# A change to a kernel

A Trainium2 kernel in raw Bass. Each change is traced through the code before it is run; then its result is given, and at the end why.

## The inputs

The reference program's inputs, by name, type and shape:

~~~text
x: float32 [16, 128, 128]
cond_1024: float32 [16, 128]
L0_cond_Wx: float32 [128, 512]
L0_cond_Wh: float32 [128, 512]
L0_cond_b: float32 [512]
L0_attn_W_theta: float32 [32, 128]
L0_attn_W_phi: float32 [32, 128]
L0_attn_W_g: float32 [128, 128]
L0_cond2_Wx: float32 [128, 512]
L0_cond2_Wh: float32 [128, 512]
L0_cond2_b: float32 [512]
L0_ffn_W1: float32 [128, 512]
L0_ffn_b1: float32 [512]
L0_ffn_W2: float32 [512, 128]
L0_ffn_b2: float32 [128]
~~~

## The kernel

This version passes the check below. Lines that stand in the diff are not repeated here, as marked.

~~~python
import math
from contextlib import ExitStack
import concourse.bass as bass
from concourse import mybir
def build(nc, x, cond, l1_wx, l1_wh, l1_b, w_theta, w_phi, w_g,
          l2_wx, l2_wh, l2_b, f_w1, f_b1, f_w2, f_b2, out):
    f32 = mybir.dt.float32
    bf16 = mybir.dt.bfloat16
    f16 = mybir.dt.float16
    ALU = mybir.AluOpType
    ACT = mybir.ActivationFunctionType
    NB, T, D = x.shape
    H = D
    LAT = w_theta.shape[0]
    P = 128
    CH = P // NB
    NCH = T // CH
    ITER = NCH // 2
    STEPS = 2 * CH
    NJ = f_w1.shape[1] // P
    WARM1 = [2, 1, 1, 2, 2, 2, 2, 3]
    WARM2 = [1, 1, 0, 1, 1, 1, 1, 1]
    GI, GF, GO, GG = range(4)
    FIG = [GG, GF, GI]
    HS = 2.0 ** 14
    H_UNIT = 2.0 * HS
    SC_OUT = 1.0 / math.sqrt(D)
    ctx = ExitStack()
    with ctx:
        def sb(name, shape, dt=f32):
            return ctx.enter_context(nc.sbuf_tensor(name, shape, dt))
        def ps(name):
            return ctx.enter_context(nc.psum_tensor(name, [P, 512], f32))
        def sem(name):
# ... lines 35 to 41 stand in the diff
        wh = [sb(f"wh{n}", [P, 4 * H]) for n in (1, 2)]
        bias = [sb(f"bias{n}", [P, 4 * H]) for n in (1, 2)]
        cond_rows = sb("cond_rows", [NB, H])
        h0 = sb("h0", [P, NB])
        wh_parts = [sb(f"wh_parts{n}", [P, 3, 4 * H], bf16) for n in (1, 2)]
        wh_rest = [sb(f"wh_rest{n}", [P, 4 * H]) for n in (1, 2)]
        wtp = sb("wtp", [P, 2, D])
        wg_rows = sb("wg_rows", [P, D])
        proj = sb("proj", [P, 2, D])
        w1 = sb("w1", [P, NJ * P])
        w2 = sb("w2", [P, NJ, D])
        b1 = sb("b1", [P, NJ])
        b2 = sb("b2", [P, D])
        gates = sb("gates", [P, 2, 4 * NB])
        ogate = sb("ogate", [P, NB])
        ogate1 = sb("ogate1", [P, NB])
        h_hi = sb("h_hi", [P, STEPS, NB], f16)
        h_lo = sb("h_lo", [P, STEPS, NB], f16)
        prods = sb("prods", [P, 2 * NB])
        warm = sb("warm", [P, 1])
# ... lines 62 to 72 stand in the diff
        ob = [ps("ob0"), ps("ob1")]
        cell = ps("cell")
        bankU, bankV, bankY = ps("bankU"), ps("bankV"), ps("bankY")
        c_psum, tanhc = cell[:, 0:NB], cell[:, NB:2 * NB]
        s_id = sem("s_id")
        s_w2l = sem("s_w2l")
        s_x0 = sem("s_x0")
        rows_loaded = [sem("rows_loaded0"), sem("rows_loaded1")]
        x_tr = sem("x_tr")
        x_cp = sem("x_cp")
        cond_tr = sem("cond_tr")
        wtp_cleared = sem("wtp_cleared")
        bias1_cleared = sem("bias1_cleared")
        s_attn_w = sem("s_attn_w")
        proj_mm = sem("proj_mm")
        s_const = sem("s_const")
        wx_ready = sem("wx_ready")
        wh_ready = sem("wh_ready")
        bias_ready = sem("bias_ready")
        s_wx1 = sem("s_wx1")
        s_wh1 = sem("s_wh1")
        s_b1 = sem("s_b1")
# ... lines 95 to 101 stand in the diff
        tanh_done = [sem("tanh_done1"), sem("tanh_done2")]
        prod_done = [sem("prod_done1"), sem("prod_done2")]
        c_ready = [sem("c_ready1"), sem("c_ready2")]
        h_ready = [sem("h_ready1"), sem("h_ready2")]
        hi_ready = [sem("hi_ready1"), sem("hi_ready2")]
# ... lines 107 to 122 stand in the diff
        y_copied = sem("y_copied")
        y_stored = [sem("y_stored0"), sem("y_stored1")]
        block = ctx.enter_context(nc.Block())
        def gate_cols(g):
            return slice(g * H, (g + 1) * H)
        x_ctb = x.rearrange("b (c t) d -> c t b d", t=CH)
        out_tb = out.rearrange("b (c t) d -> c t b d", t=CH)
        def split_wh(eng, e, layer):
            done, w, parts, rest = s_part[layer], wh[layer], wh_parts[layer], wh_rest[layer]
            e.tensor_scalar(parts[:, 0, :], w[:], 1.0 / H_UNIT, None, ALU.mult).then_inc(done, 1)
            eng.wait_ge(done, 1)
            if layer == 0:
                e.scalar_tensor_tensor(out=rest[:], in0=w[:], scalar=1.0 / H_UNIT, in1=parts[:, 0, :],
                                       op0=ALU.mult, op1=ALU.subtract).then_inc(done, 1)
            else:
                e.tensor_scalar(rest[:], w[:], 1.0 / H_UNIT, None, ALU.mult).then_inc(done, 1)
                eng.wait_ge(done, 2)
                e.tensor_tensor(out=rest[:], in0=rest[:], in1=parts[:, 0, :], op=ALU.subtract).then_inc(done, 1)
            eng.wait_ge(done, 2 + layer)
            e.tensor_copy(parts[:, 1, :], rest[:]).then_inc(done, 1)
            eng.wait_ge(done, 3 + layer)
            e.tensor_tensor(out=parts[:, 2, :], in0=rest[:], in1=parts[:, 1, :], op=ALU.subtract).then_inc(done, 1)
        def start_h(layer):
            nc.vector.memset(h_hi[:, STEPS - 1, :], 0.0).then_inc(hi_ready[layer], 1)
            nc.vector.memset(h_lo[:, STEPS - 1, :], 0.0).then_inc(lo_ready[layer], 1)
            nc.vector.memset(gates[:, 0, 0:NB], 0.0)
        @block.sync
        def _(sp):
# ... lines 151 to 196 stand in the diff
            pool.wait_ge(s_id, 1)
            nc.gpsimd.affine_select(out=ident[:], in_=ident[:], compare_op=ALU.not_equal, fill=1.0, base=0,
                                    pattern=[[-1, P]], channel_multiplier=1).then_inc(s_id, 1)
            nc.gpsimd.memset(wtp[:], 0.0).then_inc(wtp_cleared, 1)
            pool.wait_ge(wtp_cleared, 1)
            pool.dma_start(wtp[0:LAT, 0, :], w_theta).then_inc(s_attn_w, 16)
            pool.dma_start(wtp[0:LAT, 1, :], w_phi).then_inc(s_attn_w, 16)
            pool.dma_start(wg_rows[:], w_g).then_inc(s_attn_w, 16)
            nc.gpsimd.memset(bias[1][:], 0.0).then_inc(s_setA, 1)
            pool.wait_ge(s_setA, 1)
            pool.dma_start(bias[1][0:1, :], l2_b.unsqueeze(0)).then_inc(s_w2l, 16)
            pool.dma_start(wx[1][:], l2_wx).then_inc(s_w2l, 16)
            pool.dma_start(wh[1][:], l2_wh).then_inc(s_w2l, 16)
            pool.dma_start(w1[:], f_w1).then_inc(s_w2l, 16)
# ... lines 211 to 223 stand in the diff
                if g == GO:
                    return ob[p][:, 0:P]
                return fig[p][:, 0:3 * P].rearrange("p (t g b) -> p t g b", g=3, b=NB)[:, :, FIG.index(g), :]
            def moving(tile, g):
                return tile if g == GO else tile.rearrange("p (t b) -> p t b", b=NB)
            def bias_gate(layer, p, g):
                return nc.tensor.matmul(gate_out(p, g), bias[layer][:, gate_cols(g)], moving(ones[:, :], g),
                                        start=g in (FIG[0], GO), stop=False, skip_group_check=True)
            def project_gate(layer, p, g, tile):
                return nc.tensor.matmul(gate_out(p, g), wx[layer][:, gate_cols(g)], moving(tile, g),
                                        start=False, stop=False, skip_group_check=True)
            def keep_warm(bank, n):
                for _ in range(n):
                    nc.tensor.matmul(bank[:, :], warm_w[:], warm_x[:], start=True, stop=True)
            def initial(layer):
                for g in FIG + [GO]:
                    dst = ob[0][:, 0:NB] if g == GO else fig[0][:, FIG.index(g) * NB:FIG.index(g) * NB + NB]
                    nc.tensor.matmul(dst, wh[layer][:, gate_cols(g)], h0[:], start=False, stop=True,
                                     skip_group_check=True)
            def step(layer, s, count):
                p, t = s // CH, s % CH
                def passes(h, gs):
                    for g in gs:
                        if g == GO:
                            dst = ob[p][:, NB * t:NB * t + NB]
                        else:
                            c0 = (3 * t + FIG.index(g)) * NB
                            dst = fig[p][:, c0:c0 + NB]
                        for part in range(3):
                            last = nc.tensor.matmul(dst, wh_parts[layer][:, part, gate_cols(g)],
                                                    h[:, (s - 1) % STEPS, :],
                                                    start=False, stop=True, skip_group_check=True)
                    return last
                pe.wait_ge(hi_ready[layer], count)
                passes(h_hi, FIG)
                pe.wait_ge(lo_ready[layer], count)
                passes(h_lo, FIG).then_inc(fig_ready[layer], 1)
                passes(h_hi, [GO])
                passes(h_lo, [GO]).then_inc(o_ready[layer], 1)
            pe.wait_ge(s_id, 2)
            pe.wait_ge(rows_loaded[0], 16)
# ... lines 265 to 287 stand in the diff
                    step(0, s, i * STEPS + (s + 1))
# ... lines 289 to 294 stand in the diff
                    if t == 3:
                        pe.wait_ge(x_cp, i * 2 + (p + 2))
                    if t in (3, 4, 5, 6):
# ... lines 298 to 348 stand in the diff
                                        w1[:, j * P:j * P + P],
                                        ring[:, CH * half:CH * half + CH, :].rearrange("p t b -> p (t b)"),
                                        start=True, stop=True)
# ... lines 352 to 392 stand in the diff
            for j in range(4):
                last = ffn_up(1, j)
            last.then_inc(u_ready, 1)
            for j in range(4):
                pe.wait_ge(relu_done, 4 * NCH + 1 + j)
                last = ffn_down(j)
            last.then_inc(y_ready, 1)
        @block.scalar
        def _(act):
            act.dma_start(wh[0][:], l1_wh).then_inc(s_wh1, 16)
            act.dma_start(wx[0][:], l1_wx).then_inc(s_wx1, 16)
            act.wait_ge(bias1_cleared, 1)
            act.dma_start(bias[0][0:1, :], l1_b.unsqueeze(0)).then_inc(s_b1, 16)
            act.wait_ge(s_id, 2)
            nc.scalar.activation(warm[:], ident[:, 0:1], ACT.Tanh)
            act.wait_ge(x_tr, 1)
            nc.scalar.copy(xT[:, 0, :], bankU[:, 0:P]).then_inc(x_cp, 1)
# ... lines 410 to 417 stand in the diff
                act.wait_ge(fig_ready[layer], n1)
                nc.scalar.activation(gates[:, s % 2, NB:4 * NB], fig[p][:, 3 * NB * t:3 * NB * (t + 1)],
                                     ACT.Tanh, scale=0.5).then_inc(gates_done[layer], 1)
                act.wait_ge(o_ready[layer], n1)
                nc.scalar.activation(ogate[:], ob[p][:, NB * t:NB * t + NB], ACT.Tanh,
                                     scale=0.5).then_inc(tanh_done[layer], 1)
                act.wait_ge(tanh_done[layer], n * 3 + 1)
                nc.scalar.activation(ogate1[:], ogate[:], ACT.Identity, bias=HS, scale=HS).then_inc(tanh_done[layer], 1)
# ... lines 426 to 431 stand in the diff
                    p, t = s // CH, s % CH
                    if t == 1:
                        c = act.snap(i * 2 + (p + 1))
# ... lines 435 to 446 stand in the diff
        @block.vector
# ... lines 448 to 467 stand in the diff
                dve.wait_ge(gates_done[layer], n1)
                nc.vector.scalar_tensor_tensor(out=prods[:], in0=gates[:, p, 2 * NB:4 * NB], scalar=1.0,
                                               in1=gates[:, p, 0:2 * NB], op0=ALU.add,
                                               op1=ALU.mult).then_inc(prod_done[layer], 1)
                dve.wait_ge(prod_done[layer], n1)
                nc.vector.scalar_tensor_tensor(out=c_psum, in0=prods[:, 0:NB], scalar=0.5,
                                               in1=prods[:, NB:2 * NB], op0=ALU.mult,
                                               op1=ALU.add).then_inc(c_ready[layer], 1)
                nc.vector.scalar_tensor_tensor(out=gates[:, 1 - p, 0:NB], in0=prods[:, 0:NB], scalar=0.5,
                                               in1=prods[:, NB:2 * NB], op0=ALU.mult,
                                               op1=ALU.add)
                dve.wait_ge(tanh_done[layer], n * 3 + 3)
                nc.vector.tensor_tensor(out=h_hi[:, s, :], in0=ogate1[:], in1=tanhc,
                                        op=ALU.mult).then_inc(hi_ready[layer], 1)
                nc.vector.tensor_tensor(out=ring[:, s, :], in0=ogate1[:], in1=tanhc,
                                        op=ALU.mult).then_inc(h_ready[layer], 1)
                dve.wait_ge(h_ready[layer], n1)
                nc.vector.tensor_tensor(out=h_lo[:, s, :], in0=ring[:, s, :], in1=h_hi[:, s, :],
                                        op=ALU.subtract).then_inc(lo_ready[layer], 1)
            with dve.Fori(0, ITER) as i:
                for s in range(STEPS):
                    step(0, s, i * STEPS + s)
                    p, t = s // CH, s % CH
                    if t == CH - 1:
                        c = dve.snap(i * 2 + p)
                        nc.vector.tensor_copy(hist[:, bass.ds(c, 1), :].rearrange("p c n -> p (c n)"),
                                              ring[:, CH * p:CH * p + CH, :].rearrange("p t b -> p (t b)")
# ... lines 495 to 521 stand in the diff
                                        b1[:, j:j + 1], 0.0, ALU.add, ALU.max).then_inc(relu_done, 1)
            with dve.Fori(0, ITER) as i:
                for s in range(STEPS):
                    p, t = s // CH, s % CH
                    step(1, s, i * STEPS + s)
                    c = i * 2 + p
                    if t == 2:
                        dve.wait_ge(u_ready, c + 1)
                        relu_block(0)
# ... lines 531 to 538 stand in the diff
                                                op=ALU.add).then_inc(y_copied, 1)
            for j in range(4):
                if j == 0:
                    dve.wait_ge(u_ready, NCH + 1)
                relu_block(j)
            dve.wait_ge(y_stored[1], 16 * ITER + 16)
            dve.wait_ge(y_ready, NCH + 1)
            nc.vector.tensor_tensor(out=y_sb[:, 1, :], in0=bankY[:, 0:D], in1=b2[:], op=ALU.add).then_inc(y_copied, 1)
_INS = ['x', 'cond_1024', 'L0_cond_Wx', 'L0_cond_Wh', 'L0_cond_b', 'L0_attn_W_theta', 'L0_attn_W_phi', 'L0_attn_W_g',
        'L0_cond2_Wx', 'L0_cond2_Wh', 'L0_cond2_b', 'L0_ffn_W1', 'L0_ffn_b1', 'L0_ffn_W2', 'L0_ffn_b2']
def kernel(**inputs):
    import numpy as _np
    import concourse.bacc as _bacc
    from concourse import mybir as _mybir
    from concourse.bass_utils import run_bass_kernel_spmd as _run
    nc = _bacc.Bacc("TRN2", target_bir_lowering=False, num_devices=1)
    arrays, args = {}, []
    for name in _INS:
        a = _np.ascontiguousarray(inputs[name])
        arrays[f"in_{name}_dram"] = a
        args.append(nc.dram_tensor(f"in_{name}_dram", a.shape, _mybir.dt.from_np(a.dtype), kind="ExternalInput").ap())
    x = inputs['x']
    out = nc.dram_tensor("out_0_dram", tuple(x.shape), _mybir.dt.float32, kind="ExternalOutput").ap()
    build(nc, *args, out)
    r = _run(nc, [arrays], core_ids=[0])
    return r.results[0]["out_0_dram"]
~~~

## The check

Each version is built for the chip and then run in the instruction-level simulator with its race detector on. The run must end, and the outputs must be finite and agree with the reference within bounds. A version can fail by a data race, a semaphore race, a deadlock, NaN or inf, wrong values, a read of memory that it has not written, or a refusal by the build. The simulator fills memory that was never written with NaN and refuses most reads of bytes that still belong to an earlier tile.

## Change 1, to the kernel above

~~~diff
--- before.py
+++ after.py
@@ -35,7 +35,7 @@
             return ctx.enter_context(nc.semaphore(name))
         x_rows = sb("x_rows", [P, 2, D])
         xT = sb("xT", [P, NCH + 1, P])
-        x2T = sb("x2T", [P, NCH + 1, P])
+        x2c = sb("x2c", [P, 2, P])
         ident = sb("ident", [P, P])
         ones = sb("ones", [P, P])
         wx = [sb(f"wx{n}", [P, 4 * H]) for n in (1, 2)]
@@ -62,11 +62,10 @@
         warm_w = sb("warm_w", [P, P], bf16)
         warm_x = sb("warm_x", [P, 512], bf16)
         ring = sb("ring", [P, STEPS, NB])
-        hist = sb("hist", [P, NCH, P])
-        hpg = sb("hpg", [P, 2, 2, 2 * D])
+        hist = sb("hist", [P, NCH + 1, P])
+        rows = sb("rows", [P, 2, 2 * D])
+        rows_t = sb("rows_t", [P, NB, 2 * D])
         pb = sb("pb", [P, NB, D])
-        xin = sb("xin", [P, 2, P])
-        xres = sb("xres", [P, 2, P])
         relu = sb("relu", [P, NJ, P])
         y_sb = sb("y_sb", [P, 2, D])
         fig = [ps("fig0"), ps("fig1")]
@@ -95,7 +94,7 @@
         s_setA = sem("s_setA")
         s_setB = sem("s_setB")
         h0_done = sem("h0_done")
-        proj_done = sem("proj_done")
+        bankY_read = sem("bankY_read")
         fig_ready = [sem("fig_ready1"), sem("fig_ready2")]
         o_ready = [sem("o_ready1"), sem("o_ready2")]
         gates_done = [sem("gates_done1"), sem("gates_done2")]
@@ -107,16 +106,13 @@
         lo_ready = [sem("lo_ready1"), sem("lo_ready2")]
         s_part = [sem("s_part1"), sem("s_part2")]
         hist_done = sem("hist_done")
-        a_mm1 = sem("a_mm1")
-        a_cp1 = sem("a_cp1")
-        a_mm2 = sem("a_mm2")
-        a_cp2 = sem("a_cp2")
-        a_mm3 = sem("a_mm3")
-        x2_first = sem("x2_first")
-        x2_done = sem("x2_done")
-        xin_loaded = [sem("xin_loaded0"), sem("xin_loaded1")]
-        xres_loaded = [sem("xres_loaded0"), sem("xres_loaded1")]
-        xp_done = sem("xp_done")
+        rows_ready = sem("rows_ready")
+        rows_moved = [sem("rows_moved0"), sem("rows_moved1")]
+        outer_ready = sem("outer_ready")
+        pb_act = sem("pb_act")
+        pb_dve = sem("pb_dve")
+        attn_ready = sem("attn_ready")
+        x2_ready = sem("x2_ready")
         u_ready = sem("u_ready")
         relu_done = sem("relu_done")
         y_ready = sem("y_ready")
@@ -151,46 +147,33 @@
             sp.dma_start(x_rows[:, 0, :], x_ctb[0]).then_inc(rows_loaded[0], 16)
             sp.dma_start(cond_rows[:], cond).then_inc(s_x0, 16)
             sp.dma_start(x_rows[:, 1, :], x_ctb[1]).then_inc(rows_loaded[1], 16)
-            with sp.Fori(0, ITER - 1) as i:
-                for p in range(2):
-                    c = sp.snap(i * 2 + (p + 2))
-                    sp.wait_ge(x_tr, i * 2 + (p + 1))
-                    sp.dma_start(x_rows[:, p, :], x_ctb[bass.ds(c, 1)].rearrange("o t b d -> (o t) b d")
-                                 ).then_inc(rows_loaded[p], 16)
-            sp.wait_ge(x_tr, NCH - 1)
-            sp.dma_start(x_rows[:, 0, :], x_ctb[NCH - 1]).then_inc(rows_loaded[0], 16)
-            sp.wait_ge(x2_done, NB // 4)
-            sp.wait_ge(s_setB, 1)
-            sp.dma_start(xres[:, 1, :], x2T[:, NCH, :]).then_inc(xres_loaded[1], 16)
+            sp.sem_inc(rows_moved[0], 32)
+            sp.sem_inc(rows_moved[1], 16)
+            def move_rows(c, slot):
+                sp.wait_ge(bankY_read, c + 3)
+                sp.dma_start(rows_t[c * CH:(c + 1) * CH, :, :], rows[:, slot, :]).then_inc(rows_moved[slot], 16)
+            for c in range(NCH):
+                if c < NCH - 1:
+                    sp.wait_ge(x_tr, c + 1)
+                    sp.dma_start(x_rows[:, c % 2, :], x_ctb[min(c + 2, NCH - 1)]).then_inc(rows_loaded[c % 2], 16)
+                if c >= 1:
+                    move_rows(c - 1, c % 2)
+            move_rows(NCH - 1, 0)
             sp.sem_inc(y_stored[0], 16)
             sp.sem_inc(y_stored[1], 32)
-            def bring(i, half):
-                c = i * 2 + half
-                if not (isinstance(c, int) and c == 0):
-                    sp.wait_ge(y_ready, c)
-                sp.dma_start(xres[:, half:half + 1, :], x2T[:, bass.ds(c, 1), :]).then_inc(xres_loaded[half], 16)
-                if not (isinstance(c, int) and c == 0):
-                    sp.wait_ge(xp_done, c)
-                sp.dma_start(xin[:, 1 - half:2 - half, :], x2T[:, bass.ds(c + 1, 1), :]).then_inc(xin_loaded[1 - half], 16)
-            def store(c, slot, count):
-                sp.wait_ge(y_copied, count + 1)
-                sp.dma_start(out_tb[c], y_sb[:, slot, :]).then_inc(y_stored[slot], 16)
-            bring(0, 0)
-            bring(0, 1)
-            store(0, 0, 2)
+            sp.wait_ge(y_copied, 3)
+            sp.dma_start(out_tb[0], y_sb[:, 0, :]).then_inc(y_stored[0], 16)
             with sp.Fori(1, ITER) as i:
-                bring(i, 0)
-                c1 = sp.snap(i * 2 - 1)
-                sp.wait_ge(y_copied, c1 + 3)
-                sp.dma_start(out_tb[bass.ds(c1, 1)].rearrange("o t b d -> (o t) b d"), y_sb[:, 1, :]).then_inc(y_stored[1], 16)
-                bring(i, 1)
-                c2 = sp.snap(i * 2)
-                sp.wait_ge(y_copied, c2 + 3)
-                sp.dma_start(out_tb[bass.ds(c2, 1)].rearrange("o t b d -> (o t) b d"), y_sb[:, 0, :]).then_inc(y_stored[0], 16)
-            store(NCH - 1, 1, NCH + 1)
+                for slot in (1, 0):
+                    c = sp.snap(i * 2 - slot)
+                    sp.wait_ge(y_copied, c + 3)
+                    sp.dma_start(out_tb[bass.ds(c, 1)].rearrange("o t b d -> (o t) b d"), y_sb[:, slot, :]
+                                 ).then_inc(y_stored[slot], 16)
+            sp.wait_ge(y_copied, NCH + 2)
+            sp.dma_start(out_tb[NCH - 1], y_sb[:, 1, :]).then_inc(y_stored[1], 16)
             for slot in range(2):
                 sp.wait_ge(y_stored[slot], 16 * (NCH // 2 + 1 + slot))
-        SETB = 1 + 3 + 1
+        SETB = 2 + 3 + 1
         @block.gpsimd
         def _(pool):
             nc.gpsimd.memset(ident[:], 0.0).then_inc(s_id, 1)
@@ -211,13 +194,17 @@
             pool.dma_start(w2[:], f_w2.rearrange("(j p) d -> p j d", p=P)).then_inc(s_w2l, 16)
             pool.dma_start(b1[:], f_b1.rearrange("(j p) -> p j", p=P), allow_slow_non_contiguous=True).then_inc(s_w2l, 16)
             pool.dma_start(b2[:], f_b2.unsqueeze(0).broadcast_to([P, D])).then_inc(s_w2l, 16)
-            nc.gpsimd.memset(x2T[:, NCH, :], 0.0).then_inc(s_setB, 1)
+            nc.gpsimd.memset(x2c[:, 1, :], 0.0).then_inc(s_setB, 1)
+            nc.gpsimd.memset(hist[:, NCH, :], 0.0).then_inc(s_setB, 1)
             pool.wait_ge(s_w2l, 112)
             for w in (wx[1], wh[1], bias[1]):
                 nc.gpsimd.tensor_scalar(w[:, gate_cols(GG)], w[:, gate_cols(GG)], 2.0, None, ALU.mult).then_inc(s_setB, 1)
             nc.gpsimd.tensor_scalar(w1[:], w1[:], 1.0 / H_UNIT, None, ALU.mult).then_inc(s_setB, 1)
             pool.wait_ge(s_setB, SETB)
             split_wh(pool, nc.gpsimd, 1)
+        OUTER_BANKS = [bankU, cell, bankV, bankY, fig[1]]
+        def pair_kept(q):
+            return (pb_act, pb_dve)[q % 2], q // 2 + 1
         @block.tensor
         def _(pe):
             def gate_out(p, g):
@@ -265,23 +252,25 @@
             nc.tensor.transpose(bankU[:, 0:P], x_rows[:, 0, :], ident[:]).then_inc(x_tr, 1)
             pe.wait_ge(s_x0, 16)
             nc.tensor.transpose(bankY[:, 0:NB], cond_rows[:], ident[0:NB, 0:NB]).then_inc(cond_tr, 1)
+            pe.wait_ge(s_const, 2)
+            keep_warm(bankV, 14)
             pe.wait_ge(bias_ready, 1)
-            pe.wait_ge(s_const, 1)
             for g in FIG + [GO]:
                 bias_gate(0, 0, g)
+            pe.wait_ge(h0_done, 1)
+            pe.wait_ge(wh_ready, 1)
+            initial(0)
             pe.wait_ge(x_cp, 1)
             pe.wait_ge(wx_ready, 1)
             for g in FIG + [GO]:
                 project_gate(0, 0, g, xT[:, 0, :])
-            pe.wait_ge(h0_done, 1)
-            pe.wait_ge(wh_ready, 1)
-            initial(0)
             pe.wait_ge(s_attn_w, 48)
-            nc.tensor.matmul(bankV[:, 0:P], wtp[:, 1, :], wtp[:, 0, :], start=True, stop=True)
-            nc.tensor.transpose(bankV[:, P:2 * P], wg_rows[:], ident[:]).then_inc(proj_mm, 1)
-            pe.wait_ge(proj_done, 1)
+            nc.tensor.matmul(bankY[:, 0:P], wtp[:, 1, :], wtp[:, 0, :], start=True, stop=True)
+            nc.tensor.transpose(bankY[:, P:2 * P], wg_rows[:], ident[:]).then_inc(proj_mm, 1)
             pe.wait_ge(s_part[0], 4)
-            pe.wait_ge(s_const, 2)
+            def row_products(half):
+                nc.tensor.matmul(bankY[:, 0:2 * D], ring[:, CH * half:CH * half + CH, :].rearrange("p t b -> p (t b)"),
+                                 proj[:].rearrange("p a n -> p (a n)"), start=True, stop=True).then_inc(rows_ready, 1)
             with pe.Fori(0, ITER) as i:
                 for s in range(STEPS):
                     p, t = s // CH, s % CH
@@ -289,6 +278,8 @@
                     if t == 0:
                         pe.wait_ge(rows_loaded[1 - p], i * 16 + 16 * (p + 1))
                         nc.tensor.transpose(bankU[:, 0:P], x_rows[:, 1 - p, :], ident[:]).then_inc(x_tr, 1)
+                        pe.wait_ge(bankY_read, i * 2 + (p + 1))
+                        row_products(1 - p)
                     if t in (1, 2):
                         for g in ((FIG[0], FIG[1]), (FIG[2], GO))[t - 1]:
                             bias_gate(0, 1 - p, g)
@@ -298,51 +289,42 @@
                         rhs = xT[:, bass.ds(i * 2 + (p + 1), 1), :].rearrange("p c n -> p (c n)")
                         project_gate(0, 1 - p, (FIG + [GO])[t - 3], rhs)
                     keep_warm(bankV, WARM1[t])
+            pe.wait_ge(h_ready[0], T)
+            pe.wait_ge(bankY_read, NCH + 1)
+            row_products(1)
             pe.wait_ge(s_setB, SETB)
             for g in FIG + [GO]:
                 bias_gate(1, 0, g)
             initial(1)
-            hist_b = hist[:].rearrange("p c (t b) -> p b (c t)", b=NB)
+            keep_warm(bankV, 4)
+            pe.wait_ge(bankY_read, NCH + 2)
             pe.wait_ge(hist_done, NCH)
-            def rows_pair(q):
+            pe.wait_ge(rows_moved[1], 16 * (ITER + 1))
+            pe.wait_ge(rows_moved[0], 16 * (ITER + 2))
+            def outer_pair(q):
+                if q >= len(OUTER_BANKS):
+                    pe.wait_ge(*pair_kept(q - len(OUTER_BANKS)))
+                for k in range(2):
+                    last = nc.tensor.matmul(OUTER_BANKS[q % len(OUTER_BANKS)][:, P * k:P * k + P],
+                                            rows_t[:, 2 * q + k, 0:D], rows_t[:, 2 * q + k, D:2 * D],
+                                            start=True, stop=True)
+                last.then_inc(outer_ready, 1)
+            def attend(bank, h, bs):
+                for b in bs:
+                    last = nc.tensor.matmul(bank.rearrange("p (t b) -> p b t", b=NB)[:, b, :], pb[:, b, :],
+                                            h.rearrange("p (t b) -> p b t", b=NB)[:, b, :], start=True, stop=True)
+                return last
+            PAIRS = NB // 2
+            for q in range(PAIRS + 2):
+                if q < PAIRS:
+                    outer_pair(q)
                 if q >= 2:
-                    pe.wait_ge(a_cp1, q - 1)
-                for k in range(2):
-                    last = nc.tensor.matmul((bankU, bankV)[q % 2][:, 256 * k:256 * k + 256],
-                                            hist_b[:, 2 * q + k, :], proj[:].rearrange("p a n -> p (a n)"),
-                                            start=True, stop=True)
-                last.then_inc(a_mm1, 1)
-            def outer_pair(q):
-                pe.wait_ge(a_cp1, q + 1)
-                if q >= 4 and q % 2 == 0:
-                    pe.wait_ge(a_cp2, q // 2 - 1)
-                for k in range(2):
-                    c0 = P * (2 * (q % 2) + k)
-                    last = nc.tensor.matmul((bankY, cell)[q // 2 % 2][:, c0:c0 + P], hpg[:, q % 2, k, 0:D],
-                                            hpg[:, q % 2, k, D:2 * D], start=True, stop=True)
-                last.then_inc(a_mm2, 1)
-            def out_quad(q):
-                pe.wait_ge(a_cp2, q + 1)
-                if q >= 2:
-                    pe.wait_ge(x2_done, q - 1)
-                for k in range(4):
-                    last = nc.tensor.matmul((fig[1], ob[1])[q % 2][:, P * k:P * k + P], pb[:, 4 * q + k, :],
-                                            hist_b[:, 4 * q + k, :], start=True, stop=True)
-                last.then_inc(a_mm3, 1)
-            PAIRS = NB // 2
-            rows_pair(0)
-            for q in range(1, PAIRS):
-                rows_pair(q)
-                outer_pair(q - 1)
-                if q % 2 == 0 and q >= 4:
-                    out_quad(q // 2 - 2)
-            out_quad(PAIRS // 2 - 2)
-            outer_pair(PAIRS - 1)
-            out_quad(PAIRS // 2 - 1)
-            pe.wait_ge(x2_first, NB // 4)
+                    pe.wait_ge(*pair_kept(q - 2))
+                    last = attend(ob[1][:, 0:P], hist[:, 0, :], (2 * q - 4, 2 * q - 3))
+            last.then_inc(attn_ready, 1)
+            pe.wait_ge(x2_ready, 1)
             for g in FIG + [GO]:
-                last = project_gate(1, 0, g, x2T[:, 0, :])
-            last.then_inc(xp_done, 1)
+                project_gate(1, 0, g, x2c[:, 0, :])
             pe.wait_ge(s_part[1], 5)
             def ffn_up(half, j):
                 return nc.tensor.matmul(bankU[:, P * j:P * j + P],
@@ -352,41 +334,40 @@
             def ffn_down(j):
                 return nc.tensor.matmul(bankY[:, 0:D], relu[:, j, :], w2[:, j, :], start=False, stop=(j == NJ - 1))
             def residual(half):
-                return nc.tensor.matmul(bankY[:, 0:D], xres[:, half, :], ident[:], start=True, stop=False)
+                return nc.tensor.matmul(bankY[:, 0:D], x2c[:, half, :], ident[:], start=True, stop=False)
             with pe.Fori(0, ITER) as i:
                 for s in range(STEPS):
                     p, t = s // CH, s % CH
                     step(1, s, i * STEPS + (s + 1))
                     c = i * 2 + p
                     if t == 0:
-                        for j in range(2):
-                            ffn_up(1 - p, j)
+                        ffn_up(1 - p, 0)
+                        ffn_up(1 - p, 1)
                     if t == 1:
-                        for j in range(2, 4):
-                            last = ffn_up(1 - p, j)
-                        last.then_inc(u_ready, 1)
-                    if t == 2:
-                        pe.wait_ge(xres_loaded[1 - p], i * 16 + 16)
+                        ffn_up(1 - p, 2)
+                        ffn_up(1 - p, 3).then_inc(u_ready, 1)
                         pe.wait_ge(y_copied, c + 1)
                         residual(1 - p)
+                    if t == 2:
+                        h = hist[:, bass.ds(i * 2 + (p + 1), 1), :].rearrange("p c n -> p (c n)")
+                        attend(ob[1 - p][:, P:2 * P], h, range(NB)).then_inc(attn_ready, 1)
+                    if t == 3:
+                        for g in FIG:
+                            bias_gate(1, 1 - p, g)
                     if t == 4:
-                        pe.wait_ge(relu_done, c * 4 + 2)
+                        pe.wait_ge(x2_ready, i * 2 + (p + 2))
+                        bias_gate(1, 1 - p, GO)
+                    if t == 5:
+                        pe.wait_ge(relu_done, c * 4 + 4)
                         ffn_down(0)
                         ffn_down(1)
-                    if t == 5:
-                        pe.wait_ge(relu_done, c * 4 + 4)
+                    if t == 6:
                         ffn_down(2)
                         ffn_down(3).then_inc(y_ready, 1)
-                    if t == 2:
-                        pe.wait_ge(xin_loaded[1 - p], i * 16 + 16)
-                    if t in (2, 3, 6, 7):
-                        g = {2: FIG[0], 3: FIG[1], 6: FIG[2], 7: GO}[t]
-                        bias_gate(1, 1 - p, g)
-                        last = project_gate(1, 1 - p, g, xin[:, 1 - p, :])
-                    if t == 7:
-                        last.then_inc(xp_done, 1)
+                    if t in (6, 7):
+                        for g in (FIG[0:1], FIG[1:] + [GO])[t - 6]:
+                            project_gate(1, 1 - p, g, x2c[:, 1 - p, :])
                     keep_warm(bankV, WARM2[t])
-            pe.wait_ge(xres_loaded[1], 16 * (ITER + 1))
             pe.wait_ge(y_copied, NCH + 1)
             residual(1)
             pe.wait_ge(h_ready[1], T)
@@ -410,8 +391,8 @@
             act.wait_ge(cond_tr, 1)
             nc.scalar.copy(h0[:], bankY[:, 0:NB]).then_inc(h0_done, 1)
             act.wait_ge(proj_mm, 1)
-            nc.scalar.mul(proj[:, 0, :], bankV[:, 0:P], SC_OUT / H_UNIT ** 2)
-            nc.scalar.mul(proj[:, 1, :], bankV[:, P:2 * P], 1.0 / H_UNIT).then_inc(proj_done, 1)
+            nc.scalar.mul(proj[:, 0, :], bankY[:, 0:P], SC_OUT / H_UNIT ** 2)
+            nc.scalar.mul(proj[:, 1, :], bankY[:, P:2 * P], 1.0 / H_UNIT).then_inc(bankY_read, 1)
             def step(layer, s, n):
                 p, t = s // CH, s % CH
                 n1 = n + 1
@@ -426,6 +407,10 @@
                 act.wait_ge(c_ready[layer], n1)
                 nc.scalar.activation(tanhc, c_psum, ACT.Tanh,
                                      scale=0.5).then_inc(tanh_done[layer], 1)
+            def keep_rows(slot, i, c):
+                act.wait_ge(rows_moved[slot], i * 16 + 16)
+                act.wait_ge(rows_ready, c + 1)
+                nc.scalar.copy(rows[:, slot, :], bankY[:, 0:2 * D]).then_inc(bankY_read, 1)
             with act.Fori(0, ITER) as i:
                 for s in range(STEPS):
                     step(0, s, i * STEPS + s)
@@ -435,12 +420,13 @@
                         act.wait_ge(x_tr, i * 2 + (p + 2))
                         nc.scalar.copy(xT[:, bass.ds(c, 1), :].rearrange("p c n -> p (c n)"),
                                        bankU[:, 0:P]).then_inc(x_cp, 1)
-            for pair in range(NB // 2):
-                act.wait_ge(a_mm1, pair + 1)
-                if pair >= 2:
-                    act.wait_ge(a_mm2, pair - 1)
-                nc.scalar.copy(hpg[:, pair % 2, :, :].rearrange("p a n -> p (a n)"),
-                               (bankU, bankV)[pair % 2][:, :]).then_inc(a_cp1, 1)
+                    if t == 2:
+                        keep_rows(p, i, i * 2 + p)
+            keep_rows(0, ITER, NCH)
+            for q in range(0, NB // 2, 2):
+                act.wait_ge(outer_ready, q + 1)
+                nc.scalar.copy(pb[:, 2 * q:2 * q + 2, :].rearrange("p a n -> p (a n)"),
+                               OUTER_BANKS[q % len(OUTER_BANKS)][:, 0:2 * D]).then_inc(pb_act, 1)
             with act.Fori(0, ITER) as i:
                 for s in range(STEPS):
                     step(1, s, i * STEPS + s)
@@ -448,20 +434,21 @@
         def _(dve):
             nc.vector.memset(bias[0][:], 0.0).then_inc(bias1_cleared, 1)
             nc.vector.memset(ones[:], 1.0).then_inc(s_const, 1)
+            nc.vector.memset(warm_w[:], 1.0)
+            nc.vector.memset(warm_x[:], 1.0).then_inc(s_const, 1)
+            nc.vector.memset(ring[:, CH:STEPS, :], 0.0)
             start_h(0)
             dve.wait_ge(s_wh1, 16)
             nc.vector.tensor_scalar(wh[0][:, gate_cols(GG)], wh[0][:, gate_cols(GG)], 2.0, None,
                                     ALU.mult).then_inc(wh_ready, 1)
-            dve.wait_ge(wh_ready, 1)
-            split_wh(dve, nc.vector, 0)
+            dve.wait_ge(s_b1, 16)
+            nc.vector.tensor_scalar(bias[0][:, gate_cols(GG)], bias[0][:, gate_cols(GG)], 2.0, None,
+                                    ALU.mult).then_inc(bias_ready, 1)
             dve.wait_ge(s_wx1, 16)
             nc.vector.tensor_scalar(wx[0][:, gate_cols(GG)], wx[0][:, gate_cols(GG)], 2.0, None,
                                     ALU.mult).then_inc(wx_ready, 1)
-            dve.wait_ge(s_b1, 16)
-            nc.vector.tensor_scalar(bias[0][:, gate_cols(GG)], bias[0][:, gate_cols(GG)], 2.0, None,
-                                    ALU.mult).then_inc(bias_ready, 1)
-            nc.vector.memset(warm_w[:], 1.0)
-            nc.vector.memset(warm_x[:], 1.0).then_inc(s_const, 1)
+            dve.wait_ge(wh_ready, 1)
+            split_wh(dve, nc.vector, 0)
             def step(layer, s, n):
                 p = s % 2
                 n1 = n + 1
@@ -495,27 +482,13 @@
                                               ).then_inc(hist_done, 1)
             dve.wait_ge(lo_ready[0], T + 1)
             start_h(1)
-            xb = xT[:, 0:NCH, :].rearrange("p c (t b) -> p b c t", b=NB)
-            x2b = x2T[:, 0:NCH, :].rearrange("p c (t b) -> p b c t", b=NB)
-            def keep_p(q):
-                dve.wait_ge(a_mm2, 2 * q + 2)
-                nc.vector.tensor_copy(pb[:, 4 * q:4 * q + 4, :].rearrange("p a n -> p (a n)"),
-                                      (bankY, cell)[q % 2][:, :]).then_inc(a_cp2, 1)
-            def add_x(q):
-                dve.wait_ge(a_mm3, q + 1)
-                o = (fig[1], ob[1])[q % 2][:, :].rearrange("p (b n) -> p b n", b=4)
-                b4 = slice(4 * q, 4 * q + 4)
-                nc.vector.tensor_tensor(out=x2b[:, b4, 0, :], in0=o[:, :, 0:CH], in1=xb[:, b4, 0, :],
-                                        op=ALU.add).then_inc(x2_first, 1)
-                nc.vector.tensor_tensor(out=x2b[:, b4, 1:NCH, :],
-                                        in0=o[:, :, CH:T].rearrange("p b (c t) -> p b c t", t=CH),
-                                        in1=xb[:, b4, 1:NCH, :], op=ALU.add).then_inc(x2_done, 1)
-            keep_p(0)
-            for q in range(1, NB // 4):
-                keep_p(q)
-                add_x(q - 1)
-            add_x(NB // 4 - 1)
+            for q in range(1, NB // 2, 2):
+                dve.wait_ge(outer_ready, q + 1)
+                nc.vector.tensor_copy(pb[:, 2 * q:2 * q + 2, :].rearrange("p a n -> p (a n)"),
+                                      OUTER_BANKS[q % len(OUTER_BANKS)][:, 0:2 * D]).then_inc(pb_dve, 1)
             dve.wait_ge(s_setB, SETB)
+            dve.wait_ge(attn_ready, 1)
+            nc.vector.tensor_tensor(out=x2c[:, 0, :], in0=ob[1][:, 0:P], in1=xT[:, 0, :], op=ALU.add).then_inc(x2_ready, 1)
             dve.sem_inc(y_copied, 1)
             def relu_block(j):
                 nc.vector.tensor_scalar(relu[:, j, :], bankU[:, P * j:P * j + P],
@@ -531,8 +504,14 @@
                         relu_block(1)
                     if t == 3:
                         relu_block(2)
+                        xc = dve.snap(i * 2 + (p + 1))
+                        dve.wait_ge(attn_ready, i * 2 + (p + 2))
+                        nc.vector.tensor_tensor(out=x2c[:, 1 - p, :], in0=ob[1 - p][:, P:2 * P],
+                                                in1=xT[:, bass.ds(xc, 1), :].rearrange("p c n -> p (c n)"),
+                                                op=ALU.add).then_inc(x2_ready, 1)
+                    if t == 4:
                         relu_block(3)
-                    if t == 6:
+                    if t == 7:
                         dve.wait_ge(y_stored[1 - p], i * 16 + 16)
                         dve.wait_ge(y_ready, c + 1)
                         nc.vector.tensor_tensor(out=y_sb[:, 1 - p, :], in0=bankY[:, 0:D], in1=b2[:],
~~~

### Trace

1. Hunks in order.
   - `x2T` becomes `x2c` (2 chunks). `hist` gains chunk NCH. `hpg`, `xin` and `xres` go, `rows` and `rows_t` come.
   - Semaphores: `bankY_read`, `rows_ready`, `rows_moved`, `outer_ready`, `pb_act`, `pb_dve`, `attn_ready` and `x2_ready` replace the old attention set.
   - SP: static x loads plus `move_rows`; stores rewritten.
   - Pool: one more memset, SETB 6.
   - PE: `row_products` in loop 1, outer pairs over five banks, `attend` per chunk, FFN moved by a few steps.
   - ACT: proj from bankY, `keep_rows`, even pairs. DVE: ring memset, new preamble order, odd pairs, x2 at t=3, relu(3) at t=4, y at t=7.

2. Sizes. The eight-entry WARM lists give CH=8, so NB=16, and STEPS=16. The old `hist_b` pieces of 128 columns give T=128, NCH=16, ITER=8; D=128, NJ=4. Space per partition: −7680 (x2T to x2c), +512, −4096, −2048, +2048, +16384 = +5120 bytes. The sum of the printed tensors is under 100 KiB, far from 208 KiB.

3. Is the first product defined? At c=0 PE runs `row_products(1)` on ring half 1, never written by a step. `nc.vector.memset(ring[:, CH:STEPS, :], 0.0)` precedes `start_h(0)` and the split, and PE waits `s_part[0]` >= 4 and `hi_ready`. It reads zeros.

4. bankY in loop 1. The cond transpose is read by ACT, then `h0_done`; PE waits `h0_done` before the proj matmuls. Proj muls raise `bankY_read` to 1. PE at index c waits c+1, and ACT's copy at index c raises it to c+2. For c=0: 1 then 2; c=7: 8 then 9; c=15: 16 then 17. After the loop PE waits 17 and writes; the last copy gives 18, and PE waits 18. Counts agree.

5. Is the ring half whole when multiplied, and not overwritten early? PE at t=0 follows `lo_ready` for the previous step, whose subtraction follows `h_ready`. The half is rewritten eight steps later, behind `fig_ready` from later PE work. The final product waits `h_ready[0]` >= T. No gap.

6. `rows` slots. Index c holds chunk c−1 in slot c%2; `move_rows(c-1, c%2)` waits `bankY_read` >= c+2, which is that copy. Slot 0 starts at 32: index 0 needs 16, index 2 needs 32, index 4 needs 48 (the index 2 move), index 16 needs 144 = 32+7·16. Slot 1 starts at 16: index 1 needs 16, index 3 needs 32. The ends are 160 and 144, exactly PE's `16 * (ITER + 2)` and `16 * (ITER + 1)`. Each move is issued after ACT waited for the earlier one of its slot, so two DMAs never share a count in flight.

7. Layout of the move: `rows` partitions run (t b) because the stationary operand is `"p t b -> p (t b)"`. The destination is 8 partitions × 16 × 256, in the same flat order. Dim 0 alone steps partitions, as the Trainium skill's DMA page requires. The shape mismatch resembles the load of `x_ctb[0]` into `x_rows[:, 0, :]`, so flat order is the form used. All 128 partitions of `rows_t` are filled by c=0..15.

8. Can SP's merged order block? At c it waits `x_tr` >= c+1, given by PE at chunk c−1, then `bankY_read` >= c+2, given at chunk c, t=2. PE chunk c needs x chunk c+1, loaded at SP trip c−1. ACT index c needs the move of index c−2, SP trip c−1, which waits `bankY_read` >= c+1, given at index c−1. No cycle. The `x_rows` loads use slot c%2; the last pair is c=13 to slot 1 and c=14 to slot 0 with chunk 15, reaching 144 as PE asks.

9. Preamble. `s_const` >= 2 covers `ones`, `warm_w` and `warm_x`. `initial(0)` before projection only reorders sums; bias with start goes first, and `wh_ready` and `h0_done` are waited. The removed `proj_done` is replaced by `bankY_read` >= 1 before `proj` is read.

10. Outer banks. bankU: the last transpose was copied, `x_cp` >= 17 waited at t=3. cell: `h_ready[0]` >= T follows both tanhc reads. bankY: 18. fig[1]: its last ACT read precedes `h_ready`. Reuse q=5,6,7 waits `pair_kept(0,1,2)` = (act,1), (dve,1), (act,2). ACT copies 0,2,4,6 and DVE 1,3,5,7, matching `q // 2 + 1`. `attend` at q=2..9 uses b=0..15 after each kept pair, and `hist_done` >= 16.

11. `attend` clears bits over the whole bank with start=True. Does that wipe a live gate sum? At t=2 it writes ob[1−p], whose O columns ACT finished at the former half's t=7. The GO bias with start comes at t=4, after `x2_ready` >= c+2; projection comes at t=7. The two orders never interleave, and current steps use ob[p]. The first projection sums sit in fig[0] and ob[0], while the first attend uses ob[1].

12. `x2c`. PE residual(1−p) reads chunk c−1 at t=1; DVE overwrites at t=3 after `attn_ready` >= c+2, raised at t=2. Projection at t=6,7 reads chunk c+1 after `x2_ready`. At c=0 slot 1 is the pool's zero. At c=14 slot 1 gets chunk 15, at c=15 slot 0 gets chunk 16 from zero `hist[:, NCH]` and `xT[:, 16]`; final residual(1) reads chunk 15. Both memsets count in `SETB` = 6, waited by PE.

13. FFN counts. `relu_done` >= 4c+4 at t=5 follows relu(3) at DVE t=4; DVE reaches it without needing PE t=5. `y_ready` c+1 at PE t=6, DVE copy at t=7 gives `y_copied` c+2; PE waits c+1 at t=1 of c. bankU is rewritten at next t=0 after relu_done. Relu slices are rewritten at t=2 after DVE waited `y_ready`. Bank reads and writes are separated.

14. Stores: chunk 0 waits 3, loop chunk c waits c+3, chunk 15 waits 18, which the last add supplies. `y_stored` ends 144 and 160, equal to the waits. Slots: c=2i−1 uses slot 1, c=2i slot 0, as DVE writes y_sb[1−p].

15. Final PE part: bankY was read (`y_copied` >= 17), ring half 1 after `h_ready[1]` >= T. cell in layer 2: DVE's c_psum write follows `gates_done`, after ACT's pair-6 copy on the same queue.

16. No fault was found. The riskiest access is `attend(ob[1 - p][:, P:2 * P], ...)` in a gate bank; `pe.wait_ge(x2_ready, i * 2 + (p + 2))` before the starting GO bias closes it. Forecast: the version passes, with residual risk in unprinted lines.

Verdict before the run: it passes the check (chance of passing: 87 in 100).

### Result

The version passed the check.

## Why change 1 passed

A near version failed with a data race:

~~~text
RaceCondition: Single-core race (core 0)
READ(warm_x) without proper synchronization with prior op WRITE(warm_x) which is DVE instruction #4, but this READ is only synchronized with DVE instructions through #2.
Prior Instruction I-2132 : DVE Memset out=[dt.bfloat16@warm_x_set:[[512, 128], [1, 512]]] mode=Const constant=16256  update:S[s_const]++1
Current Instruction I-200 :  PE Matmult wait:S[s_const]>=1 out=[dt.float32@bankV_set:[[512, 128], [1, 512]]] in=[dt.bfloat16@warm_x_set:[[512, 128], [1, 512]], dt.bfloat16@warm_w_set:[[128, 128], [1, 128]]] start_tensor_calc=True stop_tensor_calc=True tile_size=(128, 128) tile_position=(0, 0) 
~~~

From that version to this one:

~~~diff
--- before.py
+++ after.py
@@ -253,5 +253,5 @@
             pe.wait_ge(s_x0, 16)
             nc.tensor.transpose(bankY[:, 0:NB], cond_rows[:], ident[0:NB, 0:NB]).then_inc(cond_tr, 1)
-            pe.wait_ge(s_const, 1)
+            pe.wait_ge(s_const, 2)
             keep_warm(bankV, 14)
             pe.wait_ge(bias_ready, 1)
@@ -351,12 +351,12 @@
                     if t == 2:
                         h = hist[:, bass.ds(i * 2 + (p + 1), 1), :].rearrange("p c n -> p (c n)")
-                        attend(bankY[:, D:D + P], h, range(NB)).then_inc(attn_ready, 1)
+                        attend(ob[1 - p][:, P:2 * P], h, range(NB)).then_inc(attn_ready, 1)
                     if t == 3:
                         for g in FIG:
                             bias_gate(1, 1 - p, g)
                     if t == 4:
+                        pe.wait_ge(x2_ready, i * 2 + (p + 2))
                         bias_gate(1, 1 - p, GO)
                     if t == 5:
-                        pe.wait_ge(x2_ready, i * 2 + (p + 2))
                         pe.wait_ge(relu_done, c * 4 + 4)
                         ffn_down(0)
@@ -507,5 +507,5 @@
                         xc = dve.snap(i * 2 + (p + 1))
                         dve.wait_ge(attn_ready, i * 2 + (p + 2))
-                        nc.vector.tensor_tensor(out=x2c[:, 1 - p, :], in0=bankY[:, D:D + P],
+                        nc.vector.tensor_tensor(out=x2c[:, 1 - p, :], in0=ob[1 - p][:, P:2 * P],
                                                 in1=xT[:, bass.ds(xc, 1), :].rearrange("p c n -> p (c n)"),
                                                 op=ALU.add).then_inc(x2_ready, 1)
~~~

The place most easily broken is the first `keep_warm(bankV, 14)`, which change 1 adds ahead of the gate biases. In the kernel before it, `keep_warm` stood only inside the loops, behind `pe.wait_ge(s_const, 2)`.

DVE raises `s_const` twice: once after `memset(ones[:], 1.0)`, and once after `memset(warm_x[:], 1.0)`. The `warm_w` memset between them carries no increment. The DVE memsets run bias, ones, `warm_w`, `warm_x`, so a wait for 1 orders PE through #2 only.

That is the near version's message: the PE matmul waits `S[s_const]>=1`, reads `warm_x`, and the write is DVE instruction #4, "only synchronized with DVE instructions through #2". Of the lines that differ, the one that removes this fault is `pe.wait_ge(s_const, 2)`; the others move the output of `attend` and the `x2_ready` wait, and do not touch `warm_x`. The value 2 comes only with the `warm_x` memset, behind `warm_w` in the DVE queue, which the Trainium skill describes as strict FIFO. The deciding rule, from the message and the code: a wait on a semaphore that one engine's compute instructions raise covers that engine's compute writes only up to the last one whose increment its value needs, those before it in the queue included.

The other new risks close in the code. `bankY_read` runs from 1 to 18 against waits of 1 to 18. `attend` starts in `ob[1 - p]` before that bank's GO bias, which waits for `x2_ready`.

On a chip. No chip run of this version is shown, and a pass in the simulator leaves that open.

The trace in hindsight. The forecast was right. Step 9 decided it: "`s_const` >= 2 covers `ones`, `warm_w` and `warm_x`"; step 16 ranked the `attend` bank as riskiest instead.

Step 8 is false in "ACT index c needs the move of index c−2, SP trip c−1, which waits `bankY_read` >= c+1". `move_rows(c-1, c%2)` moves the index of its own trip, so that move is in SP trip c−2 and waits `bankY_read` >= c. This is earlier, so the lack of a cycle stands.

The other counts recompute: +5120 bytes, 144 and 160 for both semaphore pairs, 18 for `bankY_read` and `y_copied`. Step 7 leaned on the form of an earlier load; the pass settles for the simulator that the shapes are accepted.

To carry over. When a change moves a reader ahead of its old wait, count which increment of the shared semaphore follows each buffer's write, and check that the new wait's value needs the last of them.
